# A change to a kernel

A Trainium2 kernel in raw Bass. Each change is traced through the code before it is run; then its result is given, and at the end why.

## The inputs

From the reference program:

~~~python
kernel_name = 'mk_adj_preln_d4_adj_r2_9d6167'
~~~

The reference program's inputs, by name, type and shape:

~~~text
x: float32 [4096, 128]
adj: float32 [4096, 4096]
L0_gnn_t: float32 [1]
L0_gnn_alpha: float32 [1]
L0_gnn_W: float32 [128, 128]
L0_gnn_b: float32 [128]
L1_gnn_ff0_w: float32 [2, 128, 128]
L1_gnn_ff1_w: float32 [2, 128, 128]
L1_gnn_attn_w: float32 [2, 256]
L1_gnn_g1: float32 [128]
L1_gnn_b1: float32 [128]
L1_gnn_g2: float32 [128]
L1_gnn_b2: float32 [128]
L2_gnn_cmt_weight: float32 [4096]
L2_gnn_W: float32 [128, 128]
L2_gnn_a: float32 [256]
~~~

## The kernel

This version passes the check below. Parts that the changes do not touch are left out, as marked.

~~~python
from contextlib import ExitStack
import concourse.bass as bass
from concourse import mybir
P = 128
ALU = mybir.AluOpType
ACT = mybir.ActivationFunctionType
F32 = mybir.dt.float32
U8 = mybir.dt.uint8
AX_X = mybir.AxisListType.X
EPS = 1e-5
class Steps:
    def __init__(self, eng, sem):
# ... lines 13 to 18 left out
    def then(self, ins):
        self.mark(ins)
        self.wait()
    def enter(self, turn, per_turn):
        self.start, self.per_turn, self.extra = self.done, per_turn, turn * per_turn
# ... lines 24 to 26 left out
def graph_layers(nc, x, adj, adj_t, diag, alpha, w0_t, bias0, ff0, ff0_t, ff1_t, attn, g1, b1, g2, b2,
                 w2, w2_t, a2, out, inputs1):
    N, D = x.shape
    T = N // P
    Q = 4
    S = T // Q
    QC = S * P
    DW = D + 1
    PW = D + 4
    HEADS = 2
    BANK = 512
    NB = (S + 2) // 3
    HALF = S // 2
    FIRST = 8
    RING, IDLE, SUMS, MASK = 0, 4, 5, 6
    HOMES = [0, 1, 2, 3, IDLE, MASK + 3, MASK + 4, MASK + 5, MASK + 6, MASK + 7, 0, 1, 2, 3, IDLE, SUMS, MASK + 6, MASK + 7,
             0, 1, 2, 3, IDLE, SUMS, 0, 1, 2, 3, IDLE, SUMS, 0, 1]
    DEEP = 32
    EDGE = (2, 3, 0, 1)
# ... lines 46 to 52 stand in the diff
        def sem(name):
            return ctx.enter_context(nc.semaphore(name))
        mask = sb("mask", [P, T * N], U8)
        X = sb("X", [P, T, D])
        G = sb("G", [P, 2, T, DW])
        ring = sb("ring", [P, 5, QC])
        U = sb("U", [P, S * DW])
        V = sb("V", [P, S, D])
        ident = sb("ident", [P, P])
# ... lines 62 to 66 left out
        stats = sb("stats", [P, S, 6])
        mean = sb("mean", [P, S])
        parts = sb("parts", [P, 3, S])
        var = sb("var", [P, S])
        dev = sb("dev", [P, S])
        scale = sb("scale", [P, S])
# ... lines 73 to 78 left out
        centre = ring[:, 0, 0:P]
        E = [ring[:, i, :] for i in range(EB)]
        spare = ring[:, 4, :]
        w0T = spare[:, 0:D]
# ... lines 83 to 95 left out
        dot_w = [w0T] + [spare[:, o + i * D:o + (i + 1) * D] for i in range(3)]
# ... lines 97 to 102 left out
        U3 = U[:, :].rearrange("p (s d) -> p s d", d=DW)
        flat = U[:, 0:S * D]
        g1c, b1c, g2c, b2c, alphac, restc, top, bigc, wbias, vbias = [cols[:, i:i + 1] for i in range(10)]
        twice, apart, squares = [parts[:, i, :] for i in range(3)]
# ... lines 107 to 109 left out
        hmean = cols[:, 24:25]
        seen = cols[:, 25:26]
        first_top, fall, vfix, wfix = [cols[:, i:i + 1] for i in range(26, 30)]
        warm = {ACT.Sqrt: cols[:, 30:31], ACT.Exp: cols[:, 31:32]}
        acc = ctx.enter_context(nc.psum_tensor("acc", [P, NB, BANK], F32))
        turn = ctx.enter_context(nc.psum_tensor("turn", [P, 2 * BANK], F32))
        mix = ctx.enter_context(nc.psum_tensor("mix", [P, NB, BANK], F32))
# ... lines 117 to 122 stand in the diff
        rank = {1: score1[:, :, 0], 2: score1[:, :, 1], 3: score2[:, :, 0]}
        row = {1: score1[:, :, 2], 2: score1[:, :, 3], 3: score2[:, :, 1]}
        EARLY = T - S
        early_top = {1: 1, 3: 4}
        late_top = {1: 2, 2: 3, 3: 5}
        kept_rows = {1: 2, 3: 4}
        def idle(g, part):
            return G[:, g, part * S:(part + 1) * S, :].rearrange("p s d -> p (s d)")[:, 0:QC]
# ... lines 131 to 135 left out
        nothing_made = sem("nothing_made")
        x_first, centre_made = sem("x_first"), sem("centre_made")
        xt_kept, x_centred = sem("xt_kept"), sem("x_centred")
        x_loaded = [sem(f"x_loaded{q}") for q in range(Q)]
# ... lines 140 to 149 left out
        f_var, f_dev, f_scale, f_norm = sem("f_var"), sem("f_dev"), sem("f_scale"), sem("f_norm")
        f2_var, f2_dev, f2_scale, f2_in = sem("f2_var"), sem("f2_dev"), sem("f2_scale"), sem("f2_in")
        h_turned, h_wide, h_projected, h_placed = sem("h_turned"), sem("h_wide"), sem("h_projected"), sem("h_placed")
        dots_spread, dots_kept = sem("dots_spread"), sem("dots_kept")
        f_turned, f_wide, f_projected, f_placed = sem("f_turned"), sem("f_wide"), sem("f_projected"), sem("f_placed")
# ... lines 155 to 160 left out
        acc_paused = [sem(f"acc_paused{b}") for b in range(NB - 1)]
# ... lines 162 to 166 left out
        acc_summed = [sem(f"acc_summed{b}") for b in range(NB)]
# ... lines 168 to 220 left out
        def last_in(home, before=T):
# ... lines 222 to 246 left out
        def _(sp):
            def load_x(t, n, loaded):
                sp.dma_start(X[:, t:t + n, :], x[t * P:(t + n) * P, :].rearrange("(s p) d -> p s d", p=P)).then_inc(loaded, 16)
            def layer0(q, some=range(T)):
                L = FIRST
                for k in some:
# ... lines 253 to 265 left out
                    elif 0 < q:
                        if k == L - 1:
                            sp.wait_ge(acc_summed[NB - 1], q)
# ... lines 269 to 272 left out
            def layer3(q):
                for k in range(T):
                    if fixed(q):
                        if k % (DEEP // Q) == 0:
                            sp.wait_ge(e_made, (2 * Q + k // (DEEP // Q) + 1) * T)
                    else:
                        if k == T - 1:
                            sp.wait_ge(acc_summed[1], q + 4 * Q)
                        else:
# ... lines 282 to 289 stand in the diff
            layer0(0, range(2, FIRST))
            load_x(2 * S, S, x_loaded[2])
            layer0(0, range(FIRST, 2 * FIRST))
            load_x(3 * S, S, x_loaded[3])
            layer0(0, range(2 * FIRST, T))
            for q in range(1, Q):
                layer0(q)
# ... lines 297 to 320 left out
            def bring_back(q):
                if q == 0:
                    sp.wait_ge(post_done, 2 * Q)
                else:
                    sp.wait_ge(f_turned, q + Q + 1)
                sp.dma_start(V[:, :, :].rearrange("p s d -> p (s d)"), span(inputs1, q * QC, QC)).then_inc(back, 16)
# ... lines 327 to 350 left out
        def _(pool):
            nc.gpsimd.memset(ident[:, :], 0.0).then_inc(consts_made, 1)
# ... lines 353 to 362 left out
            pool.wait_ge(x_loaded[1], 16)
# ... lines 364 to 366 left out
        def _(pe):
            def products(before, k, lhs, g, done, fix, some=range(S), narrow_after=False):
                for s in some:
# ... lines 370 to 374 left out
                    mm = pe.matmul(acc[:, b, (s % 3) * DW:(s % 3) * DW + DW], lhs[:, s * P:(s + 1) * P], g,
                                   start=(k == 0 and s % 3 == 0), stop=(k == T - 1), skip_group_check=True)
                    if k == T - 1 and (s % 3 == 2 or s == S - 1):
                        mm.then_inc(acc_summed[b], 1)
                    elif s == S - 1:
                        mm.then_inc(done, 1)
                    elif fix and k == EARLY - 1 and s % 3 == 2:
                        mm.then_inc(acc_paused[b], 1)
            def wide_products(before, k, moving, g, used, fix):
                for c in range(2):
# ... lines 385 to 388 left out
                    mm = pe.matmul(acc[:, c, :], g, moving[:, c * BANK:(c + 1) * BANK], start=(k == 0), stop=(k == T - 1),
                                   skip_group_check=True)
                    if k == T - 1:
                        mm.then_inc(acc_summed[c], 1)
                    elif c == 1:
                        mm.then_inc(used, 1)
                    elif fix and k == EARLY - 1:
                        mm.then_inc(acc_paused[0], 1)
            def spread(col, dst):
                return pe.transpose(dst, col.broadcast_to([P, P]), ident[:, :])
            def turn_v():
                for s in range(S):
                    mm = pe.transpose(turn[:, s * P:(s + 1) * P], V[:, s, :], ident[:, :])
                return mm
            def feed(h, p, weights, wide, spreads, posts):
                at = p if h == 0 else Q if h == 1 else p - 2 * Q + 1
                def turned():
                    pe.wait_ge(f_norm, p + 1)
                    wait(pe, rows_kept, spreads)
                    if h == 1:
                        for s in range(S):
                            mm = pe.transpose(turn[:, s * P:(s + 1) * P], G[:, 1, (p - Q) * S + s, 0:P], ident[:, :])
                    else:
                        mm = turn_v()
                    mm.then_inc(f_turned, 1)
                def project():
                    pe.wait_ge(f_wide, at + 1)
                    wait(pe, f_placed, p if h < 3 else p - Q)
                    wait(pe, post_done, posts)
                    for s in range(S):
                        dst = mix[:, 0, s * 4:s * 4 + 4] if h == 1 else mix[:, s // 3, (s % 3) * PW:(s % 3) * PW + wide]
                        mm = pe.matmul(dst, U[:, s * P:(s + 1) * P], weights, start=True, stop=True, skip_group_check=True)
                    mm.then_inc(f_projected, 1)
                return turned, project
            def post1(h, q, spreads, feeds):
                j = q + h * Q
                def sums_back():
# ... lines 426 to 430 left out
                    for s in range(S):
                        mm = pe.matmul(mix[:, s // 3, (s % 3) * DW:(s % 3) * DW + DW], U[:, s * P:(s + 1) * P], back_w[h],
                                       start=True, stop=True, skip_group_check=True)
                    mm.then_inc(rows_back, 1)
# ... lines 435 to 438 left out
                def apply():
                    pe.wait_ge(n_wide, j + 1)
                    pe.wait_ge(f_placed, feeds)
                    for s in range(S):
                        mm = pe.matmul(mixed[:, s * P:(s + 1) * P], U[:, s * P:(s + 1) * P], ff1T[:, h, :],
                                       start=True, stop=True, skip_group_check=True)
                    mm.then_inc(ff_done, 1)
                return (sums_back, apply) if h == 0 else (sums_back, turned, apply)
            def spread_top(i):
                pe.wait_ge(top_placed, i)
                spread(top, one).then_inc(top_spread, 1)
            def spread_rows(m, feeds=0):
                wait(pe, f_wide, feeds)
                pe.wait_ge(rq_ready, m + 1)
                wait(pe, rows_kept, m)
                for s in range(S):
                    mm = spread(rq[:, s:s + 1], turn[:, s * P:(s + 1) * P])
                mm.then_inc(rows_spread, 1)
            def run(h, q, hooks):
                n = q + h * Q
                for k in range(T):
                    if h == 0:
                        pe.wait_ge(*loaded0(q, k))
                        if fixed(q) and q == 0 and k < S:
                            if k < HALF - 1:
                                pe.wait_ge(h_placed, k + 1)
                            elif k <= HALF:
                                pe.wait_ge(f_norm if k < HALF else f_placed, 1)
                        elif fixed(q) and q == 0 and k % S == 0:
                            pe.wait_ge(f_placed, k // S + 1)
                        lhs, used = tile0(q, k), slot_used
                    elif h == 4:
                        pe.wait_ge(*deep(q, k))
                        if fixed(q) and q == 0 and k % S == 0:
                            pe.wait_ge(f_norm, 4 * Q + k // S + 1)
                        lhs, used = stream3[:, k % DEEP, :], deep_used
                    else:
                        pe.wait_ge(e_made, (n - Q) * T + k + 1)
                        if fixed(q) and q == 0 and k % S == 0:
                            if h == 2:
                                pe.wait_ge(f_norm, 2 * Q + k // S + 1)
                            else:
                                pe.wait_ge(g_scaled[k // S], fixes[h])
                        lhs, used = edges(h, q)[k % len(edges(h, q))], e_used
                        if k == 0 and h != 2 and not (fixed(q) and q == 0):
                            pe.wait_ge(fixed_v, fixes[h])
                    fix = fixes[h] if h in fixes and fixed(q) and q == 0 else 0
                    before = None if fixed(n) and n == 0 else taken(h, q - 1) if not (fixed(q) and q == 0) else taken(h - 1, Q - 1)
                    if h in (1, 2, 4):
                        wide_products(before, k, lhs, G[:, h % 2, k, 0:P], used, fix)
                    else:
                        products(before, k, lhs, G[:, h % 2, k, :], used, fix, narrow_after=fixed(n) and n == 3 * Q)
# ... lines 491 to 516 stand in the diff
                for h, raw in enumerate(ff0raw + [w2raw]):
# ... lines 518 to 524 stand in the diff
                for h in range(HEADS):
                    pe.matmul(mix[:, h, 0:D], affine, back_w[h][:, 0:D], start=True, stop=True, skip_group_check=True)
                pe.matmul(mix[:, 2, 0:4], affine, qv[:, 0:4], start=True, stop=True, skip_group_check=True)\
                    .then_inc(back_summed, 1)
            def spread_dots():
                pe.wait_ge(back_placed, 1)
                for c in range(4):
                    mm = spread(qcol[:, c:c + 1], mix[:, 0, c * P:(c + 1) * P])
                mm.then_inc(dots_spread, 1)
            run(0, 1, {3: turn_weights_back, 6: spread_dots})
            for q in range(2, Q - 1):
                run(0, q, {})
            run(0, Q - 1, {23: lambda: spread_top(early_top[1]), 26: lambda: spread_rows(0)})
            def spread_fold():
                pe.wait_ge(fold_made, 1)
                pe.wait_ge(f_placed, 2 * Q)
                for s in range(S):
                    mm = spread(fold[:, s:s + 1], mixed[:, s * P:(s + 1) * P])
                mm.then_inc(fold_spread, 1)
            def turn_rows(h):
                pe.wait_ge(r_made, h)
                pe.transpose(mix[0:T, 2, 0:P], row[h], ident[:, :]).then_inc(rows_turned, 1)
            def stage1(q, more={}):
                m = kept_rows[1]
                if fixed(q) and q == 0:
                    own = feed(1, 2 * Q - 1, qcol, 4, 1, Q)
                    ks = [17, 18, 19, 21, 22, 23, 25]
                    run(1, q, at(ks, own + (lambda: spread_top(late_top[1]), lambda: spread_rows(1), spread_fold,
# ... lines 553 to 590 left out
            def post3(q):
                def sums_back():
                    pe.wait_ge(acc_taken, taken(4, q + 1))
                    for s in range(S - 1):
                        mm = pe.transpose(turn[:, s * P:(s + 1) * P], U[:, s * P:(s + 1) * P], ident[:, :])
                    mm.then_inc(sums_turned, 1)
                def columns():
                    pe.wait_ge(col_summed, q + 1)
                    pe.matmul(mix[:, 2, 0:32], gather, col_part, start=True, stop=True, skip_group_check=True).then_inc(col_gathered, 1)
# ... lines 600 to 604 left out
            for k in range(T):
                pe.wait_ge(*deep(Q - 1, k))
                for c in range(2):
# ... lines 608 to 610 left out
                    mm = pe.matmul(acc[:, c, 0:n], G[:, 0, k, 0:P], stream3[:, k, c * BANK:c * BANK + n], start=(k == 0), stop=(k == T - 1),
                                   skip_group_check=True)
                    if k == T - 1:
                        mm.then_inc(acc_summed[c], 1)
# ... lines 615 to 617 left out
            for k in range(T):
                mm = pe.matmul(acc[:, 2, 0:D], stream3[:, k, (S - 1) * P:S * P], G[:, 0, k, 0:D], start=(k == 0), stop=(k == T - 1),
                               skip_group_check=True)
                if k in hooks:
                    hooks[k]()
            mm.then_inc(last_summed, 1)
        @block.scalar
        def _(act):
            def settle():
                act.copy(seen, ident[:, 0:1])
            def ready(func):
                act.activation(warm[func], ident[:, 0:1], func)
            def normalise(dst, src, mul, add, func, done, n=S):
                for s in range(n):
                    ins = act.activation(dst(s), src(s), func, bias=add(s), scale=mul(s))
# ... lines 633 to 636 left out
            def of_v(s):
                return V[:, s, :]
            def deviation(got, n, done):
                act.wait_ge(got, n)
                act.activation(dev[:, :], var[:, :], ACT.Sqrt).then_inc(done, 1)
            def widen(got, n, done, scale_=None, bias_=None, halves=None):
                act.wait_ge(got, n)
                for c in range(2):
                    src, dst = turn[:, c * BANK:(c + 1) * BANK], U[:, c * BANK:(c + 1) * BANK]
                    if halves is not None:
                        ins = act.activation(dst, src, ACT.Identity, accum_out=hpart[c])
                    elif scale_ is not None:
                        ins = act.activation(dst, src, ACT.Identity, bias=bias_, scale=scale_)
                    else:
# ... lines 651 to 671 stand in the diff
                if h == 2:
                    act.wait_ge(rows_kept, 1)
                    settle()
                    normalise(of_v, of_x, lambda s: blocks(norms[:, 0, :], q, 1, s), lambda s: blocks(norms[:, 1, :], q, 1, s),
                              ACT.Relu, f2_in)
                    act.wait_ge(f2_in, q + Q + 1)
                    act.dma_start(span(inputs1, q * QC, QC), V[:, :, :].rearrange("p s d -> p (s d)")).then_inc(saved, 16)
                    for step in between:
                        step()
                    return
                elif fixed(p) and p == 0:
# ... lines 683 to 690 stand in the diff
                                  ACT.Relu, f_norm)
                        return
                    normalise(of_v, of_x, local(scale), local(shift), ACT.Relu, f2_in if h == 1 else f_norm)
                    if h == 1:
                        deviation(f2_var, q + 1, f2_dev)
                        act.wait_ge(f2_scale, q + 1)
                        normalise(lambda s: blocks(G[:, 1, :, :], q, 1, s)[:, 0, 0:D - 1], lambda s: V[:, s, 0:D - 1],
                                  local(scale), local(shift), ACT.Identity, f_norm)
# ... lines 699 to 701 left out
                if h == 3:
                    wait(act, half_summed, 0 if fixed(q) and q == 0 else q * 1)
                    widen(f_turned, at + 1, f_wide, halves=True)
                else:
                    widen(f_turned, at + 1, f_wide)
                for step in between:
                    step()
                act.wait_ge(f_projected, at + 1)
                if h == 1:
                    act.copy(blocks(score1, q), mix[:, 0, 0:4 * S].rearrange("p (s c) -> p s c", c=4)).then_inc(f_placed, 1)
                    return
                for b in range(NB):
                    c = width(b)
                    got = mix[:, b, 0:c * PW].rearrange("p (s d) -> p s d", d=PW)
                    ins = act.copy(blocks(G[:, h % 2, :, :], q, c, 3 * b)[:, :, 0:D], got[:, :, 0:D])
# ... lines 717 to 719 left out
            def early_exponentials(h):
                s_ = SLOPE[h]
                act.wait_ge(bias_made, early_top[h])
                act.activation(G[:, h % 2, 0:EARLY, D], rank[h][:, 0:EARLY], ACT.Exp, bias=vbias, scale=s_).then_inc(v_made, 1)
                act.activation(rank[h][:, 0:EARLY], rank[h][:, 0:EARLY], ACT.Exp, bias=wbias, scale=1.0 - s_).then_inc(w_made, 1)
                act.wait_ge(rq_shifted, fixes[h])
                act.activation(rq[:, :], rq[:, :], ACT.Exp, scale=-(1.0 - s_)).then_inc(rq_ready, 1)
            def exponentials(h):
# ... lines 728 to 730 left out
                act.activation(v_second if h == 2 else G[:, h % 2, lo:T, D], rank[h][:, lo:T], ACT.Exp, bias=vbias, scale=s_).then_inc(v_made, 1)
                act.activation(rank[h][:, lo:T], rank[h][:, lo:T], ACT.Exp, bias=wbias, scale=1.0 - s_).then_inc(w_made, 1)
                act.wait_ge(row_shifted, h)
                act.activation(row[h], row[h], ACT.Exp, scale=-(1.0 - s_)).then_inc(r_made, 1)
            def late_rows(h):
# ... lines 736 to 741 left out
                act.activation(wfix, fall, ACT.Exp, scale=1.0 - s_).then_inc(fix_made, 1)
                act.wait_ge(rows_spread, kept_rows[h])
                rows_out(late_home[h])
                if h == 1:
                    act.wait_ge(fold_spread, 1)
                    act.copy(U2[:, 0, :], mix[:, 0, :])
                    act.copy(U2[:, 1, :], mix[:, 1, :]).then_inc(fold_kept, 1)
# ... lines 749 to 754 left out
            def put_right(h):
                act.wait_ge(fix_made, fixes[h])
                act.activation(rank[h][:, 0:EARLY], rank[h][:, 0:EARLY], ACT.Copy, scale=wfix).then_inc(fixed_w, 1)
# ... lines 758 to 762 left out
            def rows_columns(m, h, q):
# ... lines 764 to 766 left out
                act.copy(rq[:, :], blocks(row[h], q)).then_inc(rq_ready, 1)
            def rows_out(home):
                act.copy(home[:, 0:BANK], turn[:, 0:BANK])
                act.copy(home[:, BANK:2 * BANK], turn[:, BANK:2 * BANK]).then_inc(rows_kept, 1)
            def keep_turned(h):
                act.wait_ge(rows_turned, h)
                act.copy(turned_rows, mix[0:T, 2, 0:P]).then_inc(rows_ready, 1)
# ... lines 774 to 780 left out
            def second_rows(q):
# ... lines 782 to 786 left out
                act.copy(blocks(G[:, 0, :, :], q)[:, :, D - 1], span(v_second, q * S, S)).then_inc(f_norm, 1)
            def wide_take(n):
                wait(act, post_done, n)
                for c in range(2):
                    act.wait_ge(acc_summed[c], n + 1)
                    act.copy(U2[:, c, :], acc2[:, c, :]).then_inc(acc_taken, 1)
            def take(n, later=True):
                wait(act, post_done, n)
                for b in range(NB):
                    w = width(b) * DW
                    act.wait_ge(acc_summed[b], n + 1 - (2 * Q if later and b == NB - 1 else 0))
                    act.copy(U[:, b * 3 * DW:b * 3 * DW + w], acc[:, b, 0:w]).then_inc(acc_taken, 1)
            def post1(h, q, beside=(), fed=False):
# ... lines 800 to 815 left out
                if h == 0:
                    move_blocks(act, q, (2, 3))
                    act.wait_ge(blocks_moved, 256 * (q + 1))
                    for c in range(2):
                        half = slice(c * BANK, (c + 1) * BANK)
# ... lines 821 to 827 left out
                act.activation(mixed3, mixed3, ACT.Relu).then_inc(exp_made, 1)
                if h == 0:
                    act.wait_ge(elu_made, q + 1)
                    act.activation(V[:, :, :], V[:, :, :], ACT.Copy, bias=-1.0, scale=1.0 / HEADS).then_inc(half_made, 1)
# ... lines 832 to 836 left out
            for q in range(Q):
                if q > 0:
                    act.wait_ge(x_loaded[q], 16)
                feed(0, q, q)
            def post0(q):
                act.wait_ge(f_placed, q + Q)
                settle()
                act.activation(V[:, :, :], blocks(G[:, 0, :, :], q)[:, :, 0:D], ACT.Copy, scale=restc).then_inc(own_made, 1)
# ... lines 845 to 883 left out
            def stage3(q):
# ... lines 885 to 888 left out
                feed(4, q - 1 + 4 * Q, q - 1)
# ... lines 890 to 893 left out
            def store(q):
# ... lines 895 to 897 left out
                act.dma_start(span(out.rearrange("(t p) d -> p t d", p=P), q * S, S), V[:, :, :]).then_inc(stored, 16)
# ... lines 899 to 901 left out
            for c in range(2):
                act.wait_ge(acc_summed[c], 5 * Q)
                n = BANK - c * P
                act.copy(U2[:, c, 0:n], acc[:, c, 0:n]).then_inc(acc_taken, 1)
        @block.vector
        def _(dve):
            st = Steps(dve, dve_step)
            STAGE0, STAGE1, STAGE2, STAGE3 = 23, 6, 12, 7
            V3 = V[:, :, :]
            Uf = U3[:, :, 0:D]
# ... lines 912 to 917 stand in the diff
                        dve.bn_stats(stats[:, s, :], src(s))
                def rest():
# ... lines 920 to 932 stand in the diff
                st.then(dve.reciprocal(scale[:, :], dev[:, :]))
                if keep is not None:
                    i, q = keep
                    st.mark(dve.tensor_copy(blocks(norms[:, i, :], q), scale[:, :]))
                ins = dve.scalar_tensor_tensor(shift[:, :], mean[:, :], -1.0, scale[:, :], ALU.mult, ALU.mult)
                if keep is not None:
                    st.then(ins)
# ... lines 940 to 946 stand in the diff
                def input_ready():
                    if fixed(p) and p == 2 * Q - 1:
                        dve.wait_ge(*all_summed(0, Q - 1))
                        st.mark(dve.memset(G[:, 1, q * S:T, D - 1], 1.0))
                    dve.wait_ge(f2_in, q + 1)
                def dots(c):
                    if c == 0:
                        dve.wait_ge(f_norm, p + 1)
                    else:
                        st.wait()
                    for s in range(S):
                        ins = dve.scalar_tensor_tensor(V[:, s, :], blocks(G[:, 1, :, :], q, 1, s)[:, 0, 0:D], 1.0, dot_w[c],
                                                       ALU.mult, ALU.mult, accum_out=blocks(score1, q, 1, s)[:, 0, c:c + 1])
                    if c == 3:
                        ins.then_inc(f_placed, 1)
                    else:
                        st.mark(ins)
                def second_scales():
                    scales(f2_dev, q + 1, f2_scale, keep=(2, q))
                def halves():
                    dve.wait_ge(f_wide, p - 2 * Q + 2)
                    wait(dve, half_summed, 0 if fixed(q) and q == 0 else q * 1)
                    dve.scalar_tensor_tensor(hmean, hpart[0], hpart[1], hmean, ALU.add, ALU.add).then_inc(half_summed, 1)
                steps = statistics(lambda s: blocks(X, q, 1, s)[:, 0, :], f_var) + [first_scales]
                if h == 1:
                    half, rest = statistics(of_v, f2_var)
                    steps += [lambda: (input_ready(), half()), rest, second_scales]
                if h == 1 and not (fixed(p) and p == 2 * Q - 1):
                    steps += [lambda c=c: dots(c) for c in range(4)]
                if h == 3:
                    steps += [halves]
                return steps
            def of_v(s):
                return V[:, s, :]
            def early_of(h):
# ... lines 982 to 984 left out
                def second():
# ... lines 986 to 991 left out
                    dve.tensor_scalar(rq[:, :], row[h][:, 0:S], first_top, 0.0, ALU.add, ALU.max).then_inc(rq_shifted, 1)
                return [first, second]
            def biases(h, largest):
                dve.tensor_scalar(vbias, largest, -SLOPE[h], None, ALU.mult)
                dve.tensor_scalar(wbias, largest, -(1.0 - SLOPE[h]), None, ALU.mult).then_inc(bias_made, 1)
            def top_of(h):
# ... lines 998 to 1001 left out
                def second():
# ... lines 1003 to 1011 left out
                    if late:
# ... lines 1013 to 1018 left out
                        dve.tensor_tensor(fold, fold, later, ALU.subtract).then_inc(fall_made, 1)
                    dve.tensor_scalar(row[h], row[h], bigc, 0.0, ALU.add, ALU.max).then_inc(row_shifted, 1)
                return [first, second]
            def scale_sums(h):
                if h == 1:
                    dve.wait_ge(fold_kept, 1)
                    for c in range(2):
# ... lines 1026 to 1029 left out
                        dve.tensor_tensor(acc[:, c, :], acc[:, c, :], U2[:, c, :], ALU.mult).then_inc(acc_scaled, 1)
                    return
                dve.wait_ge(fold_made, fixes[h])
                for b in range(NB):
# ... lines 1034 to 1040 left out
                    dve.tensor_tensor(sums, sums, f, ALU.mult).then_inc(acc_scaled, 1)
            def scale_g(h, part):
# ... lines 1043 to 1048 left out
                dve.tensor_tensor(gp[:, :, 0:D], gp[:, :, 0:D], v, ALU.mult).then_inc(g_scaled[part], 1)
            def run(h, q, hooks):
                m = q + (h - 1) * Q
                early = fixed(q) and q == 0 and h in fixes
                slots = edges(h, q)
                L = len(slots)
                if early:
                    dve.wait_ge(rows_kept, kept_rows[h] - 1)
                else:
                    dve.wait_ge(rows_loaded[h, q], 16)
                if early:
                    dve.wait_ge(w_made, early_top[h])
                elif fixed(q) and q == 0:
                    dve.wait_ge(w_made, late_top[h])
                elif h in fixes:
                    dve.wait_ge(fixed_w, fixes[h])
                for k in range(T):
                    if early and k == EARLY:
                        dve.wait_ge(rows_kept, kept_rows[h])
                        dve.wait_ge(w_made, late_top[h])
                    if k >= L:
                        dve.wait_ge(e_used, m * (T - 1) + k - L + 1)
                    elif early and k == SPARE:
                        if h == 1:
                            dve.wait_ge(*read0(Q - 1, (SPARE + 1) * S - 1))
                        else:
                            dve.wait_ge(e_used, (m - 1) * (T - 1) + (SPARE + 1) * S)
                    elif fixed(q) and m == 0:
                        if k == 0:
                            dve.wait_ge(mask_made, Q * T)
                        dve.wait_ge(*read0(Q - 1, last_in(EDGE[k - (k > SPARE)])))
                    else:
                        i = k - (early and k > SPARE)
                        if i < EB - 1:
                            dve.wait_ge(e_used, m * (T - 1) - 2 + i)
                        else:
                            dve.wait_ge(*(all_summed(h - 1, Q - 1) if fixed(q) and q == 0 else all_summed(h, q - 1)))
                    dve.scalar_tensor_tensor(slots[k % L], late_home[h] if early and k >= EARLY else rows_home[h, q], rank[h][:, k:k + 1], span(mask, (q * T + k) * QC, QC),
                                             ALU.max, ALU.mult).then_inc(e_made, 1)
                    if k in hooks:
# ... lines 1089 to 1108 stand in the diff
            def own_feed(q):
                return [lambda: (dve.wait_ge(x_loaded[q], 16), own[q][0]())] + own[q][1:]
            def masks(q, hooks):
                if fixed(q) and q == Q - 1:
                    dve.wait_ge(acc_summed[NB - 1], Q - 1)
                    dve.wait_ge(mask_made, (Q - 1) * T)
                for k in range(T):
                    if last_of(q) and k % (T // FIRST) == 0 and last_in(MASK + k // (T // FIRST)) is not None:
# ... lines 1117 to 1122 left out
            def prepare():
                dve.wait_ge(weights_loaded, 16 * WEIGHTS)
                dve.wait_ge(consts_made, 2)
                dve.tensor_scalar(restc, alphac, -1.0, 1.0, ALU.mult, ALU.add)
                st.mark(dve.tensor_scalar(dsub[:, :], dsub[:, :], 0.0, -1.0, ALU.is_gt, ALU.add))
                dve.wait_ge(qv_summed, 1)
                st.mark(dve.tensor_copy(qv, one[:, 0:6]))
                st.then(dve.tensor_scalar(affine, ident[:, :], ident[:, D - 1:D], g1c, ALU.subtract, ALU.mult))
# ... lines 1131 to 1147 left out
            def post0(q):
# ... lines 1149 to 1156 left out
                def own_part():
                    st.wait()
                    dve.wait_ge(own_made, q + 1)
                    dve.scalar_tensor_tensor(Uf, Uf, alphac, V3, ALU.mult, ALU.add).then_inc(inv_ready, 1)
# ... lines 1161 to 1163 left out
                def add():
# ... lines 1165 to 1167 left out
                def self_loops():
                    dve.wait_ge(mask_made, (q + 1) * T)
                    for s in range(S):
                        ins = dve.tensor_tensor(diagonal(q, s), diagonal(q, s), ident[:, :], ALU.max)
# ... lines 1172 to 1181 left out
            def post1(h, q):
# ... lines 1183 to 1195 left out
                def some(first):
                    for s in range(first, first + HALF):
                        ins = dve.scalar_tensor_tensor(U3[:, s, 0:D], mix[:, s // 3, (s % 3) * DW:(s % 3) * DW + D], inv[:, s:s + 1],
# ... lines 1199 to 1202 left out
                def scal():
                    if h == 0:
                        dve.wait_ge(f_norm, q + 2 * Q + 1)
                    else:
                        dve.wait_ge(f_norm, q + 3 * Q)
                    scales(n_dev, j + 1, n_scale)
                def elu():
                    dve.wait_ge(exp_made, j + 1)
                    ins = dve.scalar_tensor_tensor(V3, V3, 1.0, mixed3, ALU.min, ALU.add)
# ... lines 1212 to 1215 left out
                def add():
                    if h == 0:
                        dve.wait_ge(half_made, q + 1)
                        ins = dve.tensor_tensor(blocks(X, q), blocks(X, q), V3, ALU.add)
                    else:
                        st.wait()
                        ins = dve.scalar_tensor_tensor(blocks(X, q), V3, 1.0 / HEADS, blocks(X, q), ALU.mult, ALU.add)
# ... lines 1223 to 1227 left out
                def pattern(first):
                    for s in range(first, first + HALF):
                        ins = dve.scalar_tensor_tensor(diagonal(q, s), ident[:, :], blocks(dsub, q, 1, s),
# ... lines 1231 to 1234 left out
                def small_turns():
                    dve.wait_ge(n_norm, j + 1)
                    dve.transpose(flat, V[:, :, :].rearrange("p s d -> p (s d)")).then_inc(small_turned, 1)
# ... lines 1238 to 1246 left out
            def scale_norms():
                dve.wait_ge(v_made, late_top[2])
                for i in (2, 3):
                    ins = dve.tensor_tensor(norms[:, i, :], norms[:, i, :], v_second, ALU.mult)
# ... lines 1251 to 1277 left out
            def mean_of_all():
                dve.wait_ge(half_summed, Q)
                dve.tensor_scalar(hmean, hmean, 1.0 / N, None, ALU.mult).then_inc(mean_ready, 1)
# ... lines 1281 to 1287 left out
            def post2(q):
# ... lines 1289 to 1296 left out
                def add():
# ... lines 1298 to 1322 left out
            def post3(q):
# ... lines 1324 to 1326 left out
                def divisors():
                    dve.wait_ge(col_gathered, q + 1)
                    for g in range(4):
                        some = slice(32 * g, 32 * g + 32)
# ... lines 1331 to 1337 left out
                def results(some):
                    for s in range(S)[some]:
                        sums = flat[:, s * P:(s + 1) * P] if q < Q - 1 else acc[:, 2, 0:D] if s == S - 1 else turn[:, s * P:(s + 1) * P]
                        ins = dve.scalar_tensor_tensor(V[:, s, :], sums, inv[:, s:s + 1], blocks(X, q, 1, s)[:, 0, :],
# ... lines 1342 to 1391 left out
~~~

## The check

Each version is built for the chip and then run in the instruction-level simulator with its race detector on. The run must end, and the outputs must be finite and agree with the reference within bounds. A version can fail by a data race, a semaphore race, a deadlock, NaN or inf, wrong values, a read of memory that it has not written, or a refusal by the build. The simulator fills memory that was never written with NaN and refuses most reads of bytes that still belong to an earlier tile.

## Change 1, to the kernel above

~~~diff
--- before.py
+++ after.py
@@ -46,7 +46,8 @@
     EB = len(EDGE)
     SPARE = 2
     WEIGHTS = 15
-    WARM = 7
+    WARM = 4
+    STARTS = (slice(0, 1), slice(1, S // 2), slice(S // 2, S))
     with ExitStack() as ctx:
         def sb(name, shape, dt=F32):
             return ctx.enter_context(nc.sbuf_tensor(name, shape, dt))
@@ -117,6 +118,8 @@
         mixed = mix[:, 0:2, :].rearrange("p b c -> p (b c)")
         mixed3 = mixed.rearrange("p (s d) -> p s d", d=D)
         one = mix[:, 2, 0:P]
+        turned_x = (turn[:, 0:P], turn[:, BANK:BANK + (HALF - 1) * P], turn[:, 0:HALF * P])
+        projected_x = [one if s == 0 else mixed[:, s * P:(s + 1) * P] for s in range(S)]
         U2 = U[:, 0:QC].rearrange("p (c i) -> p c i", c=2)
         acc2 = acc[:, 0:2, :]
         SLOPE = {1: 0.01, 2: 0.01, 3: 0.2}
@@ -282,8 +285,8 @@
                             sp.wait_ge(deep_used, (q - 1) * (T - 1) + k + 1)
                         sp.wait_ge(tile_added, (q - 1) * (T - 1) + max(k, 1))
                     sp.dma_start(stream3[:, k, :], span(adj[k * P:(k + 1) * P, :], q * QC, QC)).then_inc(deep_loaded[k], 16)
-            load_x(0, S // 2, x_first)
-            load_x(S // 2, S // 2, x_loaded[0])
+            load_x(0, 1, x_first)
+            load_x(1, S - 1, x_loaded[0])
             sp.dma_start(w0T, w0_t).then_inc(w0_loaded, 16)
             layer0(0, range(2))
             load_x(S, S, x_loaded[1])
@@ -491,26 +494,37 @@
                     if k in hooks:
                         hooks[k]()
             pe.wait_ge(nothing_made, 1)
-            for i in range(WARM):
-                pe.matmul(one, V[:, 0, :], V[:, 0, :], start=True, stop=True, skip_group_check=True)
+            def warm_up(n):
+                for i in range(n):
+                    pe.matmul(acc[:, NB - 1, 0:P], V[:, S - 1, :], V[:, S - 1, :], start=True, stop=True, skip_group_check=True)
+            def turn_x(g):
+                pe.wait_ge(x_loaded[0] if g else x_first, 16)
+                for i, s in enumerate(range(S)[STARTS[g]]):
+                    mm = pe.transpose(turned_x[g][:, i * P:(i + 1) * P], X[:, s, :], ident[:, :])
+                mm.then_inc(h_turned if g < 2 else f_turned, 1)
+            def centre_x(g):
+                pe.wait_ge(xt_kept, g + 1)
+                some = slice(STARTS[g].start * P, STARTS[g].stop * P)
+                pe.matmul(turned_x[g], centre, U[:, some], start=True, stop=True, skip_group_check=True).then_inc(x_centred, 1)
+            def project_x(g):
+                pe.wait_ge(h_wide if g < 2 else f_wide, g + 1 if g < 2 else 1)
+                for s in range(S)[STARTS[g]]:
+                    mm = pe.matmul(projected_x[s], V[:, s, :], w0T, start=True, stop=True, skip_group_check=True)
+                mm.then_inc(h_projected if g < 2 else f_projected, 1)
+            warm_up(WARM)
             pe.wait_ge(consts_made, 2)
-            for half in range(2):
-                pe.wait_ge(x_loaded[0] if half else x_first, 16)
-                for s in range(half * HALF, (half + 1) * HALF):
-                    mm = pe.transpose(turn[:, s * P:(s + 1) * P], X[:, s, :], ident[:, :])
-                mm.then_inc(f_turned if half else h_turned, 1)
+            turn_x(0)
+            warm_up(1)
             pe.wait_ge(centre_made, 1)
-            for half in range(2):
-                pe.wait_ge(xt_kept, half + 1)
-                pe.matmul(turn[:, half * BANK:(half + 1) * BANK], centre, U[:, half * BANK:(half + 1) * BANK],
-                          start=True, stop=True, skip_group_check=True).then_inc(x_centred, 1)
+            centre_x(0)
+            turn_x(1)
             pe.wait_ge(w0_loaded, 16)
+            project_x(0)
+            turn_x(2)
+            centre_x(1)
+            warm_up(1)
+            project_x(1)
             own = [feed(0, p, w0T, D, 0, 0) for p in range(Q)]
-            for half in range(2):
-                pe.wait_ge(f_wide if half else h_wide, 1)
-                for s in range(half * HALF, (half + 1) * HALF):
-                    mm = pe.matmul(mixed[:, s * P:(s + 1) * P], V[:, s, :], w0T, start=True, stop=True, skip_group_check=True)
-                mm.then_inc(f_projected if half else h_projected, 1)
             def scores_behind_projections():
                 pe.wait_ge(weights_loaded, 16 * WEIGHTS)
                 pe.wait_ge(f_placed, Q)
@@ -518,7 +532,7 @@
                     mm = pe.matmul(one[:, 2 * h:2 * h + 2], raw, attnc[:, 2 * h:2 * h + 2], start=True, stop=True,
                                    skip_group_check=True)
                 mm.then_inc(qv_summed, 1)
-            run(0, 0, {5: own[1][0], 6: own[1][1], 12: own[2][0], 14: own[2][1], 18: own[3][0], 21: own[3][1],
+            run(0, 0, {0: lambda: centre_x(2), 1: lambda: project_x(2), 5: own[1][0], 6: own[1][1], 12: own[2][0], 14: own[2][1], 18: own[3][0], 21: own[3][1],
                        28: scores_behind_projections})
             def turn_weights_back():
                 pe.wait_ge(affine_made, 1)
@@ -651,21 +665,34 @@
                         ins = act.copy(dst, src)
                 ins.then_inc(done, 1)
             def first_rows():
-                for half in range(2):
-                    act.wait_ge(f_turned if half else h_turned, 1)
-                    act.copy(U[:, half * BANK:(half + 1) * BANK], turn[:, half * BANK:(half + 1) * BANK]).then_inc(xt_kept, 1)
-                for half in range(2):
-                    act.wait_ge(x_centred, half + 1)
-                    act.activation(V[:, half * HALF:(half + 1) * HALF, :], turn[:, half * BANK:(half + 1) * BANK]
-                                   .rearrange("p (s d) -> p s d", d=D), ACT.Relu).then_inc(f_wide if half else h_wide, 1)
-                    if half == 0:
-                        deviation(f_var, 1, f_dev)
-                act.wait_ge(h_projected, 1)
-                act.wait_ge(f_scale, 1)
-                settle()
-                for s in range(HALF):
-                    act.activation(G[:, 0, s, 0:D], mixed3[:, s, :], ACT.Copy, scale=scale[:, s:s + 1])\
-                        .then_inc(h_placed if s < HALF - 1 else f_norm, 1)
+                def columns(g):
+                    return slice(STARTS[g].start * P, STARTS[g].stop * P)
+                def keep_turned_x(g):
+                    act.wait_ge(h_turned if g < 2 else f_turned, g + 1 if g < 2 else 1)
+                    act.copy(U[:, columns(g)], turned_x[g]).then_inc(xt_kept, 1)
+                def keep_centred_x(g):
+                    act.wait_ge(x_centred, g + 1)
+                    act.activation(V[:, STARTS[g], :], turned_x[g].rearrange("p (s d) -> p s d", d=D), ACT.Relu)\
+                        .then_inc(h_wide if g < 2 else f_wide, 1)
+                def place(g):
+                    act.wait_ge(h_projected, g + 1)
+                    act.wait_ge(f_scale, 2 if g else 1)
+                    settle()
+                    for s in range(S)[STARTS[g]]:
+                        act.activation(G[:, 0, s, 0:D], projected_x[s], ACT.Copy, scale=scale[:, s:s + 1])\
+                            .then_inc(h_placed if s < HALF - 1 else f_norm, 1)
+                keep_turned_x(0)
+                keep_centred_x(0)
+                act.wait_ge(f_var, 1)
+                act.activation(dev[:, 0:1], var[:, 0:1], ACT.Sqrt).then_inc(f_dev, 1)
+                keep_turned_x(1)
+                place(0)
+                keep_centred_x(1)
+                act.wait_ge(f_var, 2)
+                act.activation(dev[:, 1:], var[:, 1:], ACT.Sqrt).then_inc(f_dev, 1)
+                keep_turned_x(2)
+                place(1)
+                keep_centred_x(2)
             def feed(h, p, q, between=()):
                 def of_x(s):
                     return blocks(X, q, 1, s)[:, 0, :]
@@ -683,8 +710,8 @@
                     first_rows()
                     return
                 else:
-                    deviation(f_var, p - Q + 1 if h > 2 else p + 1, f_dev)
-                    act.wait_ge(f_scale, p - Q + 1 if h > 2 else p + 1)
+                    deviation(f_var, p - Q + 2 if h > 2 else p + 2, f_dev)
+                    act.wait_ge(f_scale, p - Q + 2 if h > 2 else p + 2)
                     settle()
                     if h == 4:
                         normalise(lambda s: blocks(G[:, 0, :, :], q, 1, s)[:, 0, 0:D], of_x, local(scale), local(shift),
@@ -912,6 +939,16 @@
             Ud = U3[:, :, D]
             def wide(t):
                 return t[:, :].unsqueeze(2).broadcast_to([P, S, D])
+            def moments(made, some=slice(0, S)):
+                def of(t):
+                    return t[:, some]
+                dve.tensor_tensor(of(twice), stats[:, some, 1], stats[:, some, 4], ALU.add)
+                dve.tensor_tensor(of(apart), stats[:, some, 1], stats[:, some, 4], ALU.subtract)
+                st.then(dve.tensor_tensor(of(squares), stats[:, some, 2], stats[:, some, 5], ALU.add))
+                dve.tensor_scalar(of(mean), of(twice), 0.5, None, ALU.mult)
+                dve.tensor_tensor(of(apart), of(apart), of(apart), ALU.mult)
+                st.then(dve.tensor_scalar(of(squares), of(squares), 1.0 / D, EPS, ALU.mult, ALU.add))
+                dve.scalar_tensor_tensor(of(var), of(apart), 0.25, of(squares), ALU.mult, ALU.add).then_inc(made, 1)
             def statistics(src, made):
                 def half():
                     for s in range(S // 2):
@@ -920,13 +957,7 @@
                     for s in range(S // 2, S):
                         ins = dve.bn_stats(stats[:, s, :], src(s))
                     st.then(ins)
-                    dve.tensor_tensor(twice, stats[:, :, 1], stats[:, :, 4], ALU.add)
-                    dve.tensor_tensor(apart, stats[:, :, 1], stats[:, :, 4], ALU.subtract)
-                    st.then(dve.tensor_tensor(squares, stats[:, :, 2], stats[:, :, 5], ALU.add))
-                    dve.tensor_scalar(mean[:, :], twice, 0.5, None, ALU.mult)
-                    dve.tensor_tensor(apart, apart, apart, ALU.mult)
-                    st.then(dve.tensor_scalar(squares, squares, 1.0 / D, EPS, ALU.mult, ALU.add))
-                    dve.scalar_tensor_tensor(var[:, :], apart, 0.25, squares, ALU.mult, ALU.add).then_inc(made, 1)
+                    moments(made)
                 return [half, rest]
             def scales(got, n, done, keep=None):
                 dve.wait_ge(got, n)
@@ -940,7 +971,7 @@
                     ins = dve.tensor_copy(blocks(norms[:, i + 1, :], q), shift[:, :])
                 ins.then_inc(done, 1)
             def feed(h, p, q):
-                c = p - Q + 1 if h > 2 else p + 1
+                c = p - Q + 2 if h > 2 else p + 2
                 def first_scales():
                     wait(dve, f_norm, p)
                     scales(f_dev, c, f_scale, keep=(0, q) if h == 1 else None)
@@ -1089,20 +1120,27 @@
                         hooks[k]()
             def diagonal(q, s):
                 return span(mask, q * ((T + S) * QC) + s * (QC + P), P)
-            dve.memset(V[:, 0, :], 0.0).then_inc(nothing_made, 1)
+            dve.memset(V[:, S - 1, :], 0.0).then_inc(nothing_made, 1)
             for i in range(2):
                 dve.memset(G[:, i, :, D], 1.0)
             dve.memset(G[:, 1, :, D - 1], 1.0)
             st.mark(dve.memset(hmean, 0.0))
-            own = [feed(0, p, p) for p in range(Q)]
+            own = {p: feed(0, p, p) for p in range(1, Q)}
             dve.wait_ge(consts_made, 2)
             dve.tensor_scalar(centre, ident[:, :], 1.0 / D, None, ALU.subtract).then_inc(centre_made, 1)
             dve.wait_ge(x_first, 16)
-            own[0][0]()
+            st.then(dve.bn_stats(stats[:, 0, :], X[:, 0, :]))
+            moments(f_var, slice(0, 1))
+            dve.wait_ge(f_dev, 1)
+            dve.reciprocal(scale[:, 0:1], dev[:, 0:1]).then_inc(f_scale, 1)
             dve.wait_ge(x_loaded[0], 16)
-            own[0][1]()
-            own[0][2]()
-            dve.wait_ge(f_scale, 1)
+            for s in range(1, S):
+                ins = dve.bn_stats(stats[:, s, :], X[:, s, :])
+            st.then(ins)
+            moments(f_var, slice(1, S))
+            dve.wait_ge(f_dev, 2)
+            dve.reciprocal(scale[:, 1:], dev[:, 1:]).then_inc(f_scale, 1)
+            dve.wait_ge(f_scale, 2)
             dve.wait_ge(f_projected, 1)
             dve.tensor_tensor(G[:, 0, HALF:S, 0:D], mixed3[:, HALF:, :], scale[:, HALF:].unsqueeze(2).broadcast_to([P, HALF, D]),
                               ALU.mult).then_inc(f_placed, 1)
~~~

### Trace

1. Hunks in order.
 - Constants: `WARM` 7→4; `STARTS` gives blocks 0:1, 1:4 and 4:8. S = 8, because `turn` has 1024 columns and takes S transposes of 128; HALF = 4, D = 128, T = 32, NB = 3.
 - `turned_x`: turn 0:128 (bank 0), 512:896 (bank 1), 0:512 (bank 0). `projected_x`: block 0 in `one` (mix bank 2), blocks 1-3 in mix bank 0, blocks 4-7 in mix bank 1.
 - SP: `x_first` covers block 0, `x_loaded[0]` covers blocks 1-7.
 - PE: warm-up moves to acc bank 2 and `V[:, S - 1, :]`; `turn_x`, `centre_x`, `project_x` run over three groups.
 - PE hooks: `centre_x(2)` at k=0, `project_x(2)` at k=1.
 - ACT: `first_rows` is rewritten; feed waits become p+2 and p-Q+2.
 - DVE: `moments` is factored out; block 0's statistics are split; `own` becomes a dict of 1..3; c is raised by one.

2. Does the load split still cover X? `load_x(0, 1, x_first)` fills X[:,0:1], and `load_x(1, S - 1, x_loaded[0])` fills X[:,1:8]. `turn_x(1)` and `turn_x(2)` wait `x_loaded[0]` 16, and `turn_x(0)` waits `x_first` 16. DVE waits `x_first` before block 0 and `x_loaded[0]` before `range(1, S)`. Each semaphore has one DMA, so 16 means landed.

3. Can the engines wait in a circle?
 - PE: turn0; centre0 (xt_kept 1); turn1; project0 (h_wide 1); turn2; centre1 (xt_kept 2); project1 (h_wide 2); k=0 (h_placed 1); centre2 (xt_kept 3); k=1 (h_placed 2); project2 (f_wide 1); k=2 (h_placed 3); k=3 (f_norm 1); k=4 (f_placed 1).
 - ACT: keep0 (h_turned 1); centred0 (x_centred 1); sqrt (f_var 1); keep1 (h_turned 2); place0 (h_projected 1, f_scale 1); centred1 (x_centred 2); sqrt (f_var 2); keep2 (f_turned 1); place1 (h_projected 2, f_scale 2); centred2 (x_centred 3).
 - DVE: centre_made; f_var 1; f_dev 1; f_scale 1; f_var 2; f_dev 2; f_scale 2; f_projected 1; f_placed 1.
 Walking them: xt_kept 2 precedes place0, so centre1 is reachable. h_placed 1 comes from place0, so k=0 runs and reaches centre2. place1 needs h_projected 2, issued before k=0. centred2 then supplies f_wide for project2, and DVE supplies f_placed before k=4. There is no cycle.

4. Are the placed counts right? `h_placed if s < HALF - 1 else f_norm`: s=0 gives h_placed 1, s=1 and 2 give 2 and 3, s=3 gives f_norm 1. The run waits exactly 1, 2, 3, then `f_norm` 1, then `f_placed` 1.

5. Turn banks.
 - centre0 overwrites bank 0 after xt_kept 1, the end of ACT's read.
 - turn1 writes bank 1 while ACT reads bank 0.
 - turn2 rewrites bank 0 behind project0's wait on h_wide 1, which is the end of `keep_centred_x(0)`; meanwhile ACT reads only bank 1 until f_turned.
 - centre1 waits xt_kept 2; centre2 waits xt_kept 3.
 - The next `turn_v`, at k=5, waits f_norm 2, issued by ACT after centred2.
 The Trainium skill's PSUM page makes any two engines in one bank and quadrant an error, reads included; no pair here meets.

6. Mix banks. project0 writes bank 2, read by place0. project1 writes bank 0, read by place1, and project2 writes bank 1, read by DVE after `dve.wait_ge(f_projected, 1)`. ACT's read of bank 2 is over before PE writes bank 0, since project1 waits h_wide 2, behind place0 on ACT; its read of bank 0 is over before PE writes bank 1, since project2 waits f_wide 1, behind place1. The p=1 projection touches all three, but waits f_wide 2 (ACT past both places) and f_placed 1 (DVE's read). No overlap.

7. Warm-up. V[:,7,:] is memset, then `nothing_made`. Could a late warm-up read V[7] while ACT fills it? The last is before project1; ACT writes V[4:8] after x_centred 3, incremented by a later matmul. The TensorE page states that matmuls complete in program order, so the reads have ended. acc bank 2 is next written by PE itself at k=0, s=6, with `start=True` since `s % 3 == 0`, which clears the bank's bits.

8. V, U and G afterwards. p=1's `normalise` rewrites V; project2 must be finished. ACT first waits f_scale 3, which DVE gives in own[1], after its wait on f_projected 1. U is rewritten by `widen` after f_turned 2, behind centre2 on PE. The ones in G's column D come from DVE memsets ahead of the `st.then` on the block-0 `bn_stats`, and so ahead of f_scale 1 and h_placed 1.

9. Statistics. `moments(f_var, slice(0, 1))` and `slice(1, S)` touch disjoint columns of stats, parts, mean and var. bn_stats on block 0 is awaited by `st.then`; the last of blocks 1-7 likewise. `var[:, 0:1]` is read by ACT before f_dev 1. place0's read of scale[:,0:1] is over before DVE writes scale[:,1:], which waits f_dev 2, behind place0 on ACT. place1 waits f_scale 2. p=1's reciprocal over all of scale waits f_norm 1, the last read of place1; DVE's own read of scale[:,HALF:] is earlier on its queue, with the `st.then` waits of own[1] between. DVE waits f_scale 2 itself before that read. The removed `own[0][2]` also wrote `shift`; block group 0 uses only the centre matrix and scale, so nothing printed reads it.

10. Shifted counts. f_var, f_dev and f_scale now each reach 2 for p=0. p=1 uses p+2 = 3, p=3 uses 5. With h > 2, p-Q+2 continues the same series. DVE's c and both ACT waits moved together. f_norm, f_turned, f_wide, f_projected and f_placed still gain one for p=0, so `p + 1` holds. `own_feed(q)` needs keys 1..3; the calls to it are left out.

11. Does `centre` survive until centre2? It lies in `ring[:, 0, 0:P]`. HOMES puts ring slots in use, but the gating lines 253-265 are left out. With eight slots (`FIRST`) for the earlier quarters and a later wait `acc_summed[NB - 1], q`, a ring load for the last quarter would come long after k=0 of quarter 0. The E slots start in stage 1. No printed line overwrites it earlier. w0T's bytes are used as before, by later feeds too.

12. Operand legality: outputs of 128, 384 and 512 fp32 each stay inside a bank; the rearrange of 128, 384 and 512 columns gives 1, 3 and 4 blocks, matching `V[:, STARTS[g], :]`. Only ACT and DVE read PSUM, and each DVE instruction has one PSUM input. Slices such as `dev[:, 1:]` are plain.

13. Weighing: nothing printed fails. The riskiest access is `turn_x(2)` reusing bank 0, closed by project0's `pe.wait_ge(h_wide if g < 2 else f_wide, ...)` at value 1; next is V's rewrite, closed by f_scale 3 behind f_projected 1. Residual doubt is a left-out waiter on a count that changed. The forecast is that it passes.

Verdict before the run: it passes the check (chance of passing: 84 in 100).

### Result

The version passed the check. It also gave the right result on a Trainium2 chip.

## Why change 1 passed

A near version failed with a data race:

~~~text
PsumBankConflict: PSUM bank conflict (core 0): Activation READ(turn) and the earlier PE WRITE(turn) both use PSUM bank 3, partitions 0-31, and nothing orders them: the earlier instruction is PE instruction #10 and engine Activation is only synchronized with PE instructions through #7.
Prior Instruction I-873 :  PE Matmult out=[dt.float32@turn_set+384:[[1024, 128], [1, 128]]] in=[dt.float32@ident_set:[[128, 128], [1, 128]], dt.float32@X_set+384:[[4096, 128], [1, 128]]] start_tensor_calc=True stop_tensor_calc=True is_transpose=True tile_size=(128, 128) tile_position=(0, 0)  update:S[h_turned]++1
[cut]
~~~

From that version to this one (the hunks that bear on the fault; one other is left out):

~~~diff
--- before.py
+++ after.py
@@ -119,4 +119,6 @@
         mixed3 = mixed.rearrange("p (s d) -> p s d", d=D)
         one = mix[:, 2, 0:P]
+        turned_x = (turn[:, 0:P], turn[:, BANK:BANK + (HALF - 1) * P], turn[:, 0:HALF * P])
+        projected_x = [one if s == 0 else mixed[:, s * P:(s + 1) * P] for s in range(S)]
         U2 = U[:, 0:QC].rearrange("p (c i) -> p c i", c=2)
         acc2 = acc[:, 0:2, :]
@@ -495,18 +497,18 @@
             def warm_up(n):
                 for i in range(n):
-                    pe.matmul(one, V[:, S - 1, :], V[:, S - 1, :], start=True, stop=True, skip_group_check=True)
+                    pe.matmul(acc[:, NB - 1, 0:P], V[:, S - 1, :], V[:, S - 1, :], start=True, stop=True, skip_group_check=True)
             def turn_x(g):
                 pe.wait_ge(x_loaded[0] if g else x_first, 16)
-                for s in range(S)[STARTS[g]]:
-                    mm = pe.transpose(turn[:, s * P:(s + 1) * P], X[:, s, :], ident[:, :])
+                for i, s in enumerate(range(S)[STARTS[g]]):
+                    mm = pe.transpose(turned_x[g][:, i * P:(i + 1) * P], X[:, s, :], ident[:, :])
                 mm.then_inc(h_turned if g < 2 else f_turned, 1)
             def centre_x(g):
                 pe.wait_ge(xt_kept, g + 1)
                 some = slice(STARTS[g].start * P, STARTS[g].stop * P)
-                pe.matmul(turn[:, some], centre, U[:, some], start=True, stop=True, skip_group_check=True).then_inc(x_centred, 1)
+                pe.matmul(turned_x[g], centre, U[:, some], start=True, stop=True, skip_group_check=True).then_inc(x_centred, 1)
             def project_x(g):
                 pe.wait_ge(h_wide if g < 2 else f_wide, g + 1 if g < 2 else 1)
                 for s in range(S)[STARTS[g]]:
-                    mm = pe.matmul(mixed[:, s * P:(s + 1) * P], V[:, s, :], w0T, start=True, stop=True, skip_group_check=True)
+                    mm = pe.matmul(projected_x[s], V[:, s, :], w0T, start=True, stop=True, skip_group_check=True)
                 mm.then_inc(h_projected if g < 2 else f_projected, 1)
             warm_up(WARM)
@@ -668,8 +670,8 @@
                 def keep_turned_x(g):
                     act.wait_ge(h_turned if g < 2 else f_turned, g + 1 if g < 2 else 1)
-                    act.copy(U[:, columns(g)], turn[:, columns(g)]).then_inc(xt_kept, 1)
+                    act.copy(U[:, columns(g)], turned_x[g]).then_inc(xt_kept, 1)
                 def keep_centred_x(g):
                     act.wait_ge(x_centred, g + 1)
-                    act.activation(V[:, STARTS[g], :], turn[:, columns(g)].rearrange("p (s d) -> p s d", d=D), ACT.Relu)\
+                    act.activation(V[:, STARTS[g], :], turned_x[g].rearrange("p (s d) -> p s d", d=D), ACT.Relu)\
                         .then_inc(h_wide if g < 2 else f_wide, 1)
                 def place(g):
~~~

`turn_x(1)` is issued right after `centre_x(0)`, while ACT may still be reading block 0 from `turn` in `keep_centred_x(0)`. No wait orders the two. What keeps them apart is `turned_x`: block 0 sits in `turn[:, 0:P]`, blocks 1-3 in `turn[:, BANK:BANK + (HALF - 1) * P]`, which is the other bank of `turn`.

The near version wrote `turn[:, s * P:(s + 1) * P]`, so blocks 1-3 took columns 128-511 of the bank that holds block 0. Its message names the write at `turn_set+384`, block 3, PE instruction #10. Counting four warm-ups, one transpose, one warm-up and `centre_x(0)` gives #7; the three transposes of `turn_x(1)` are #8 to #10. ACT synchronised through #7 has waited for `x_centred` 1, so the reader is likely `keep_centred_x(0)`. Their bytes differ; the bank is shared.

The rule comes from the message and the Trainium skill's PSUM page alike: two engines may not use one bank and quadrant at once, whatever the addresses. After `centre_x(0)` the first bank of `turn` is next written by `turn_x(2)`, behind `project_x(0)`'s wait on `h_wide` 1, which ends ACT's read.

The near version on a chip: not run.

The trace in hindsight. Step 5 decided it: "turn1 writes bank 1 while ACT reads bank 0" is the very pair that the near version's message reports in one bank, and the reuse by `turn_x(2)` is closed by the right wait. Step 6 does the same for `mix`, with the right banks.

Step 11 rests on the left-out lines of `layer0` and guesses when the ring is loaded. Steps 8 and 10 lean on the left-out places where `own_feed` is called. The pass settles, for the simulator, that `centre` is intact when `centre_x(2)` reads it and that no left-out waiter on a shifted count went wrong.

To carry over. When a staged PSUM hand-off is split so that TensorE fills the next group while ScalarE still reads the last, check that the two groups lie in different banks, not merely in different columns, and find the wait before each reuse of a bank.
